# A change to a kernel

A Trainium2 kernel in raw Bass. Each change is traced through the code before it is run; then its result is given, and at the end why.

## The inputs

From the reference program:

~~~python
kernel_name = 'mk_sandwich_d1_jaxref_r4_9d0476'
~~~

The reference program's inputs, by name, type and shape:

~~~text
L0_attn_x: float32 [4, 1024, 256]
L0_attn_W_dq: float32 [64, 256]
L0_attn_W_uq: float32 [256, 64]
L0_attn_W_dkv: float32 [64, 256]
L0_attn_W_uk: float32 [256, 64]
L0_attn_W_uv: float32 [256, 64]
L0_attn_W_o: float32 [256, 256]
L0_ffn_Wg: float32 [256, 8]
L0_ffn_gamma: float32 [8, 256]
L0_ffn_beta: float32 [8, 256]
L0_ffn_W1: float32 [8, 256, 1024]
L0_ffn_b1: float32 [8, 1024]
L0_ffn_W2: float32 [8, 1024, 256]
L0_ffn_b2: float32 [8, 256]
~~~

## The kernel

This version passes the check below. Parts that the changes do not touch are left out, as marked.

~~~python
# ... lines 1 to 5 stand in the diff
F32 = mybir.dt.float32
F32R = mybir.dt.float32r
BF16 = mybir.dt.bfloat16
ALU = mybir.AluOpType
ACT = mybir.ActivationFunctionType
AX = mybir.AxisListType
P = 128
B, T, C = 4, 1024, 256
N = B * T
NH, HS, KVL = 16, 16, 64
CT = C // P
CH = 512
NCH = T // CH
TC = CH // P
TB = T // P
GH = 4
NG = NH // GH
KR = 3 * HS
KM = KR + 2
VW = HS + 1
LN_EPS = 1e-5
SCRATCH = "Internal"
def settle(eng, passed):
    eng.sem_inc(passed, 1)
class Store:
    def __init__(self, nc, ctx, tag):
        self.nc, self.ctx, self.tag = nc, ctx, tag
    def sb(self, name, shape, dt=F32):
        return self.ctx.enter_context(self.nc.sbuf_tensor(f"{self.tag}_{name}", shape, dt))
    def ps(self, name, shape, dt=F32):
# ... lines 36 to 42 stand in the diff
def add_slot(slots, s, g):
    slots["q"].append(s.sb(f"q{g}", [P, 2, T], F32R))
    slots["k"].append(s.sb(f"k{g}", [P, GH, T], F32R))
# ... lines 46 to 62 stand in the diff
        for dst, src in ((qg[rows[0]], q_hi), (kg[rows[0], e::2], k_hi), (qg[rows[1]], q_hi), (kg[rows[1], e::2], k_lo),
                         (qg[rows[2]], q_lo), (kg[rows[2], e::2], k_hi)):
# ... lines 65 to 72 stand in the diff
    with ExitStack() as ctx:
        s = Store(nc, ctx, "proj")
        ident = keep["ident"]
        hi = s.sb("hi", [P, 2, 4, CH], F32R)
        lo = s.sb("lo", [P, 2, 4, CH], F32R)
        v = s.sb("v", [P, 2, TC, NH, VW])
# ... lines 79 to 115 left out
        with nc.Block() as block:
            @block.sync
            def _(sp):
                for dst, src in ((ident[:], d["ident"]),
# ... lines 120 to 127 left out
                    sp.dma_start(dst, src).then_inc(w_in, 16)
# ... lines 129 to 132 left out
                def store(b):
                    for u in range(2):
                        c = b * 2 + u
                        cols = slice(u * CH, (u + 1) * CH)
                        for m, name in ((0, "qs"), (2, "ks")):
                            dst = d[name][bass.ds(b, 1)].rearrange("o k (m p) t -> (o k) p m t", p=P)
                            sp.wait_ge(hi_done, c * 4 + m + 2)
                            sp.dma_start(dst[0, :, :, cols], hi[:, u, m:m + 2].bitcast(F32)).then_inc(stored[u], 16)
                            sp.wait_ge(lo_done, c * 4 + m + 2 + 4)
                            sp.dma_start(dst[1, :, :, cols], lo[:, u, m:m + 2].bitcast(F32)).then_inc(stored[u], 16)
                        sp.wait_ge(v_kept, c * 4 + 4 + 2)
                        vs = d["vs"][bass.ds(b, 1)].rearrange("o p k w -> (o p) (k w)")
                        part = TC * NH * VW
# ... lines 146 to 151 left out
            def _(pool):
# ... lines 153 to 155 left out
                def deviation(c, u):
                    pool.wait_ge(mv_done, c * TC + TC)
# ... lines 158 to 163 left out
                for n, (dst, value) in enumerate(((mhalf[:], -0.5), (kvw[0:KVL], 0.0), (wuqT[KVL:P], 0.0),
                                                  (v[:, :, :, :, HS:VW], 1.0),
                                                  (slots["q"][0][:].bitcast(F32), 0.0))):
                    pool.memset(dst, value).then_inc(consts, 1)
# ... lines 168 to 178 left out
            def _(dve):
                def moments(c, u, n):
# ... lines 181 to 184 left out
                    dve.wait_ge(stats_done, c * TC + TC)
# ... lines 186 to 196 left out
                dve.memset(slots["k"][0][:].bitcast(F32), 0.0).then_inc(slots["init"][0], 1)
                dve.nop().then_inc(lo_done, 4)
# ... lines 199 to 205 left out
                dve.tensor_copy(kvw[KVL:P], psQ[KVL:P, 0:2, 0:C]).then_inc(kv_kept, 1)
                def body(b):
                    for u in range(2):
                        c = b * 2 + u
                        if exists(c + 2):
                            moments(c + 2, u, b + 2)
                        dve.wait_ge(stored[u], b * PER + 1)
                        for m in range(4):
                            dve.wait_ge(hi_done, c * 4 + m + 1)
                            dve.tensor_tensor(lo[:, u, m], psQ[:, m], hi[:, u, m], ALU.subtract).then_inc(lo_done, 1)
                        if exists(c + 2):
                            normalise(c + 2, u)
# ... lines 218 to 221 left out
            def _(act):
                act.nop().then_inc(z_kept, 1)
                act.nop().then_inc(v_kept, 2)
                for u in range(2):
                    act.nop().then_inc(stored[u], 1)
# ... lines 227 to 231 left out
                def body(b):
                    for u in range(2):
                        c = b * 2 + u
                        act.wait_ge(z_made, c + 1)
                        act.activation(z[:, u], psZ[:], ACT.Copy).then_inc(z_kept, 1)
                        if exists(c + 1):
                            keep_xT(c + 1, 1 - u)
                        act.wait_ge(stored[u], b * PER + 1)
                        for m in range(4):
                            act.wait_ge(qk_made, c * 4 + m + 1)
                            act.activation(hi[:, u, m], psQ[:, m], ACT.Copy).then_inc(hi_done, 1)
                            if m % 2 == 1:
                                act.wait_ge(v_made, c * 2 + m // 2 + 1)
                                for t in range(m - 1, m + 1):
                                    act.activation(v[:, u, t, :, 0:HS], psV[:, t % 2].rearrange("p (h w) -> p h w", h=NH),
                                                   ACT.Copy).then_inc(v_kept, 1)
                with act.Fori(0, B - 1) as b:
                    body(b)
                act.wait_ge(rows_stored, 32)
                for u in range(2):
# ... lines 252 to 258 stand in the diff
                def turn(c, u):
                    pe.wait_ge(xn_done, c + 1)
                    if not (isinstance(c, int) and c == 0):
                        pe.wait_ge(xT_kept, c)
                    for t in range(TC):
# ... lines 264 to 274 left out
                pe.matmul(psQ[KVL:P, 0, 0:C], amat[:], wdq[:], start=True, stop=True).then_inc(kv_made, 1)
                turn(0, 0)
                pe.wait_ge(kv_kept, 1)
                def body(b):
                    for u in range(2):
                        c = b * 2 + u
                        pe.wait_ge(xT_kept, c + 1)
                        pe.wait_ge(z_kept, c + 1)
                        for k in range(CT):
                            ins = pe.matmul(psZ[:], wz[:, k], xnT[:, u, k], start=(k == 0), stop=(k == CT - 1))
                        ins.then_inc(z_made, 1)
                        if exists(c + 1):
                            turn(c + 1, 1 - u)
                        pe.wait_ge(z_kept, c + 2)
                        for m in range(4):
                            pe.wait_ge(lo_done, c * 4 + m + 1)
                            w = wuqT[:, m * P:(m + 1) * P] if m < 2 else kvw[:, 0, (m - 2) * P:(m - 1) * P]
                            pe.matmul(psQ[:, m], w, z[:, u], start=True, stop=True).then_inc(qk_made, 1)
                            if m % 2 == 1:
                                pe.wait_ge(v_kept, c * 4 + (m - 1) + 2)
                                for t in range(m - 1, m + 1):
                                    ins = pe.matmul(psV[:, t % 2], z[:, u, t * P:(t + 1) * P], kvw[:, 1], start=True, stop=True)
                                ins.then_inc(v_made, 1)
                with pe.Fori(0, B - 1) as b:
                    body(b)
                body(B - 1)
# ... lines 301 to 308 stand in the diff
        out.append((heads, pieces))
    for e in range(2):
        add((e, e + 2), ((0, 0, P, 0), (4, CH, P, 8)))
    for e in range(2):
        add((e, e + 2), ((1, 0, 2 * P, 1),))
    for i in range(2, TB):
# ... lines 315 to 319 left out
        if i > 5:
            for h in range(GH):
                add((h,), ((i, CH, (i - 3) * P, 4 + i),))
    return out
UNITS = max_units()
# ... lines 325 to 351 stand in the diff
        ident, identb, future = keep["ident"], keep["identb"], keep["future"]
        y = keep["y"]
        pt = s.sb("pt", [P, NPT, GH, CH])
        raw = s.sb("raw", [P, HALF_W])
        raw_hi = s.sb("raw_hi", [P, HALF_W], F32R)
        for g in range(1, NSL):
            add_slot(slots, s, g)
        qg, kg, vg, loaded = slots["q"], slots["k"], slots["v"], slots["loaded"]
        pm = s.sb("pm", [P, 2, 2, GH, 2 * TB])
        mt = s.sb("mt", [GH * 2 * TB, P], F32R)
        ot = s.sb("ot", [P, CH])
# ... lines 363 to 369 stand in the diff
        m_in = [s.sem(f"m_in{g}") for g in range(NSL)]
        started, masked = s.sem("started"), s.sem("masked")
        st_made, ex_done, pv_done, ot_done, rec_done, y_done = (
            s.sem(n) for n in ("st_made", "ex_done", "pv_done", "ot_done", "rec_done", "y_done"))
        bank_made = [s.sem(f"bank_made{i}") for i in range(NBK)]
# ... lines 375 to 506 stand in the diff
                    if whole:
                        pe.matmul(out[:, 0:squares * P].rearrange("p (s k) -> p s k", k=P), identb[:],
                                  future[:, CH - P:CH].unsqueeze(1).to_broadcast([P, squares, P]), start=True, stop=False)
                    for n, (i, k0, keys, h) in enumerate(pieces_of):
                        diag = m not in MASKED and k0 + keys == (i + 1) * P and not whole
                        end = (n + 1) * keys
                        ins = pe.matmul(out[:, end - keys:end], qg[slot][:, h // 2, i * P:(i + 1) * P],
                                        kg[slot][:, h, k0:k0 + keys], start=not whole,
                                        stop=not diag and (not whole or n == squares - 1))
# ... lines 516 to 631 stand in the diff
                    place += TC * (place >= TC)
                    if m in MASKED:
                        return dve.tensor_tensor_reduce(src, src, future[:, CH - keys:CH], 1.0, LOWEST, ALU.add, ALU.max,
                                                        pm[:, g % 2, 0, h, place:place + 1])
                    if len(pieces) > 1:
                        return dve.tensor_reduce(pm[:, g % 2, 0, h:h + 3:2, 0:TB + TC + 1:TB + TC].rearrange("p h s -> p s h"),
                                                 src.rearrange("p (s h k) -> p s h k", h=2, k=keys), AX.X, ALU.max)
                    if len(heads) > 1:
# ... lines 640 to 681 stand in the diff
NT = K * N // XT + E
CAP = N + XT
MOE_EPS = 1e-6
ROW = C + 2
TILES = N // P
def route(nc, d, keep):
    with ExitStack() as ctx:
# ... lines 689 to 692 left out
        slot = s.sb("slot", [P, K, TILES], mybir.dt.uint32)
        gb = keep["gb"]
        w1, w2 = keep["w1_0"], keep["w2_0"]
# ... lines 696 to 708 left out
        before = s.sb("before", [P, P], BF16)
# ... lines 710 to 717 left out
        which = s.sb("which", [P, K, TB])
        pick = s.sb("pick", [P, K, TB, E])
        taken = s.sb("taken", [P, TB, E], BF16)
        part = s.sb("part", [P, E])
# ... lines 722 to 749 left out
        stat, aggr, rs, step = s.sem("stat"), s.sem("aggr"), s.sem("rs"), s.sem("step")
# ... lines 751 to 764 left out
        with nc.Block() as block:
            @block.sync
            def _(sp):
                for dst, src in ((wg[:], d["wg"].rearrange("(k p) e -> p k e", p=P)), (before[:], d["before"]),
                                 (ei[:], d["ei"]), (ti[:], d["ti"]), (gam[:, 0], d["gamma"]), (gam[:, 1], d["beta"]),
                                 (etile[:], d["etile"]), (home[:], d["home"])):
                    sp.dma_start(dst, src).then_inc(c_in, 16)
# ... lines 772 to 789 left out
            def _(pool):
# ... lines 791 to 824 left out
            def _(dve):
                dve.wait_ge(consts, 3)
                def moments(n, src, call):
                    settle(dve, keep["passed"])
                    for t in range(TB):
                        dve.bn_stats(stats[:, n, t], src(t)).then_inc(stat, 1)
# ... lines 831 to 849 left out
                def pick_experts(b):
                    n = 0
                    def then(ins):
                        nonlocal n
                        n += 1
                        ins.then_inc(step, 1)
                        dve.wait_ge(step, b * STEPS_B + (n + START))
# ... lines 857 to 873 left out
                    dve.nop().then_inc(picked, 1)
# ... lines 875 to 880 left out
                    dve.tensor_copy(slot[:, :, bass.ds(b * TB, TB)], slot_f[:]).then_inc(slots_in, 1)
# ... lines 882 to 884 left out
                    dve.nop().then_inc(counting, 1)
# ... lines 886 to 889 left out
                def body(b):
                    moments(0, lambda t: head_tile(b + 1, t), b * 3 + 2)
                    if not isinstance(b, int):
                        pick_experts(b - 1)
                    normalise(b, b * 3 + 1)
                    moments(2, lambda t: xb[:, t], b * 3 + 3)
                    residual(b + 1)
                    moments(1, lambda t: head_tile(b + 1, t), b * 3 + 4)
                body(0)
                dve.wait_ge(c_in, 16 * 8)
                dve.tensor_copy(xh[:, :, C], home[:, 0:TILES]).then_inc(homes, 1)
                dve.wait_ge(consts, 4)
                dve.tensor_copy(zeros[:, :, C], home[:, TILES:]).then_inc(homes, 1)
                dve.memset(total[:], 0.0).then_inc(step, 1)
                dve.tensor_scalar(efirst[:], ei[:], float(CAP), None, ALU.mult).then_inc(step, 1)
                dve.wait_ge(step, START)
# ... lines 906 to 912 left out
                def then(ins):
                    nonlocal n
                    n += 1
                    ins.then_inc(step, 1)
                    dve.wait_ge(step, n)
# ... lines 918 to 920 left out
                dve.nop().then_inc(pad_known, 1)
                dve.nop().then_inc(weights_in, 1)
# ... lines 923 to 945 left out
                dve.nop().then_inc(rows_known, 1)
# ... lines 947 to 950 left out
            def _(act):
                act.nop().then_inc(turn_kept, 2)
                act.nop().then_inc(xf_kept, 1)
# ... lines 954 to 959 left out
                def keep_batch(b, call):
# ... lines 961 to 971 left out
                    act.activation(xf[:, bass.ds(b * TB, TB), :], xb[:], ACT.Copy).then_inc(xf_kept, 1)
# ... lines 973 to 979 left out
                act.activation(wgt[:, 1], de[:], ACT.Exp).then_inc(exp_done, 1)
            @block.tensor
            def _(pe):
                pe.wait_ge(c_in, 16 * 8)
                pe.nop().then_inc(gated, 2)
# ... lines 985 to 1014 left out
def experts(nc, d, keep):
    with ExitStack() as ctx:
        s = Store(nc, ctx, "moe")
        ident, base, gb = keep["ident"], keep["base"], keep["gb"]
        w1 = [keep["w1_0"], [s.sb(f"w1{p}", [P, CT, F], F32R) for p in "hl"]]
        w2 = [keep["w2_0"], [s.sb(f"w2{p}", [P, FT, C], F32R) for p in "hl"]]
# ... lines 1021 to 1034 left out
        ps_o = [s.ps(f"ps_o{i}", [P, C]) for i in range(2)]
# ... lines 1036 to 1038 left out
        rows_in, turned, xg_done, xh_done, xl_done, h_made, hf_done, hh_done, hl_done, up_done, out_made, o_done, stored = (
            s.sem(n) for n in ("rows_in", "turned", "xg_done", "xh_done", "xl_done", "h_made", "hf_done", "hh_done", "hl_done",
# ... lines 1041 to 1063 left out
        def part(q):
            return range(ENDS[q], ENDS[q + 1])
        def attention(eng, q):
            for t in part(q):
# ... lines 1068 to 1070 left out
                eng.tensor_tensor(z, z, y[:, b * NG + 1:(b + 1) * NG + 1, t % TB, :], ALU.add).then_inc(done[q], 1)
        def firsts(eng):
            return [eng.value_load(base[0:1, e:e + 1], min_val=e, max_val=NT - E + e) for e in range(E + 1)]
        def each(eng, first, expert, tile, late=None):
# ... lines 1075 to 1080 left out
        with nc.Block() as block:
            @block.sync
            def _(sp):
# ... lines 1084 to 1086 left out
                def fetch(slots):
                    sp.dma_start(rows[:], slots).then_inc(rows_in, 16)
# ... lines 1089 to 1107 left out
                def tile(q, r, i):
                    ahead = tile_slots(i + 2)
# ... lines 1110 to 1112 left out
                def leave(q, r):
                    if q + 1 < E // 2:
                        sp.wait_ge(out_made, first[q * 2 + r + 1])
                        settle(sp, keep["passed"])
                        sp.wait_ge(o_done, first[q * 2 + r + 1] * 2 + 2)
                        settle(sp, keep["passed"])
                        fill(q + 1, r)
                first = firsts(sp)
                each(sp, first, lambda q, r: None, tile, leave)
                sp.wait_ge(rows_in, first[E] * 16 + 32)
                settle(sp, keep["passed"])
                sp.wait_ge(o_free, first[E] + 1)
# ... lines 1125 to 1136 left out
            def _(pool):
                def read_tag(n):
                    pool.wait_ge(rows_in, n * 16)
                    settle(pool, keep["passed"])
                    pool.tensor_copy(tag[:], rows[:, :, C:ROW]).then_inc(tagged, 1)
                pool.memset(mhalf[:], -0.5).then_inc(consts, 1)
                read_tag(1)
                def tile(q, r, i):
# ... lines 1145 to 1164 left out
                    pool.nop().then_inc(o_free, 1)
# ... lines 1166 to 1181 left out
            def _(pe):
                pe.nop().then_inc(up_done, 1)
                def turn(n):
                    pe.wait_ge(rows_in, n * 16)
# ... lines 1186 to 1212 left out
                def expert(q, r):
# ... lines 1214 to 1217 left out
            def _(act):
# ... lines 1219 to 1234 left out
                def expert(q, r):
# ... lines 1236 to 1246 left out
            def _(dve):
# ... lines 1248 to 1265 left out
                def expert(q, r):
# ... lines 1267 to 1289 left out
def build(nc, d):
    with ExitStack() as ctx:
# ... lines 1292 to 1296 left out
        with ExitStack() as inner:
            slots = {part: [] for part in ("q", "k", "v", "loaded", "init")}
# ... lines 1299 to 1314 left out
def kernel(**inputs):
# ... lines 1316 to 1337 left out
    for name in _INS:
        arrays[name] = np.ascontiguousarray(arrays[name])
        d[name] = nc.dram_tensor(f"in_{name}", arrays[name].shape, mybir.dt.from_np(arrays[name].dtype),
                                 kind="ExternalInput").ap()
    d["qs"] = nc.dram_tensor("qs", (B, 2, NH * HS, T), F32, kind=SCRATCH).ap()
    d["ks"] = nc.dram_tensor("ks", (B, 2, NH * HS, T), F32, kind=SCRATCH).ap()
    d["vs"] = nc.dram_tensor("vs", (B, P, TB, NH * VW), F32, kind=SCRATCH).ap()
    d["ws"] = nc.dram_tensor("ws", (E, 2, 2, P, HALF_W), F32, kind=SCRATCH).ap()
# ... lines 1346 to 1352 left out
~~~

## The check

Each version is built for the chip and then run in the instruction-level simulator with its race detector on. The run must end, and the outputs must be finite and agree with the reference within bounds. A version can fail by a data race, a semaphore race, a deadlock, NaN or inf, wrong values, a read of memory that it has not written, or a refusal by the build. The simulator fills memory that was never written with NaN and refuses most reads of bytes that still belong to an earlier tile. The race detector takes semaphore waits and drains, with what follows from them, as order. Queue order serves between TensorE's matmuls and transposes, except in the row-tile case below; on another engine it does not order a compute instruction's write after an earlier compute instruction's read, whatever the distance. It also counts as data races, when nothing orders them, two engines on one PSUM bank and 32-partition quadrant, reads included; two matmuls from different row tiles of one tiling mode into one bank and quadrant; and two Pool instructions in which different Q7 cores both read or both write the same 16 partitions, the cores being counted from each operand's start partition. A wait on an engine's compute instruction covers its earlier compute instructions. Most reads of SBUF or PSUM bytes last written under another tensor's name are refused, padding included.

## Change 1, to the kernel above

~~~diff
--- before.py
+++ after.py
@@ -1,5 +1,4 @@
 from contextlib import ExitStack
-from itertools import islice
 import numpy as np
 import concourse.bass as bass
 from concourse import mybir
@@ -36,7 +35,7 @@
         return self.ctx.enter_context(self.nc.psum_tensor(f"{self.tag}_{name}", shape, dt))
     def sem(self, name):
         return self.ctx.enter_context(self.nc.semaphore(f"{self.tag}_{name}"))
-NSL = NG
+NSL = 3
 E, F = 8, 1024
 HALF_W = C * F // P
 assert B * NG == 2 * E
@@ -46,17 +45,17 @@
     slots["v"].append(s.sb(f"v{g}", [P, TB, GH * VW]))
     slots["loaded"].append(s.sem(f"loaded{g}"))
     slots["init"].append(s.sem(f"init{g}"))
-LOADS = 16 * (2 * 6 + 3) // NSL
+LOADS = 16 * (2 * 6 + 3)
 ONES = 16 * 2
 def load_ones(sp, d, slots, slot):
     for e in range(2):
         sp.dma_start(slots["k"][slot][64 * e + KR:64 * e + KM, e::2, :].bitcast(F32), d["rows01"][1]
                      ).then_inc(slots["loaded"][slot], 16)
-def load_group(sp, d, slots, b, g):
-    slot = g % NSL
+def load_group(sp, d, slots, group):
+    b, g, slot = group // NG, group % NG, group % NSL
     loaded, qg, kg = slots["loaded"][slot], slots["q"][slot], slots["k"][slot]
-    qs, ks = (d[n][bass.ds(b + g // NG, 1)].rearrange("o k c t -> (o k) c t") for n in ("qs", "ks"))
-    heads = slice(g % NG * GH * HS, (g % NG + 1) * GH * HS)
+    qs, ks = (d[n][b] for n in ("qs", "ks"))
+    heads = slice(g * GH * HS, (g + 1) * GH * HS)
     q_hi, q_lo, k_hi, k_lo = (t[part, heads].rearrange("(p e c) t -> e c p t", e=2, c=HS) for t in (qs, ks) for part in range(2))
     for e in range(2):
         rows = [slice(64 * e + n * HS, 64 * e + (n + 1) * HS) for n in range(3)]
@@ -65,8 +64,8 @@
             sp.dma_start(dst.bitcast(F32), src[e]).then_inc(loaded, 16)
     for e in range(2):
         sp.dma_start(qg[64 * e + KR:64 * e + KM].bitcast(F32), d["rows01"][0]).then_inc(loaded, 16)
-    w = slice(g % NG * GH * VW, (g % NG + 1) * GH * VW)
-    sp.dma_start(slots["v"][slot][:], d["vs"][bass.ds(b + g // NG, 1)].rearrange("o p k w -> (o p) k w")[:, :, w]
+    w = slice(g * GH * VW, (g + 1) * GH * VW)
+    sp.dma_start(slots["v"][slot][:], d["vs"][b][:, :, w]
                  ).then_inc(loaded, 16)
 STORES = 16 * (4 + 1)
 def project(nc, d, keep, slots):
@@ -252,7 +251,7 @@
                     act.wait_ge(stored[u], PER + 1)
                 act.wait_ge(slots["init"][0], 1)
                 load_ones(act, d, slots, 0)
-                load_group(act, d, slots, 0, 0)
+                load_group(act, d, slots, 0)
                 body(B - 1)
             @block.tensor
             def _(pe):
@@ -301,8 +300,9 @@
 BLOCKS = [(c, j) for c in range(NCH) for j in range((c + 1) * TC)]
 STEPS = [(c, j, p) for c, j in BLOCKS for p in range(2)]
 NB, NS = len(BLOCKS), len(STEPS)
-NPT = 4
+NPT = 6
 DIAG = [n for n, (c, j) in enumerate(BLOCKS) if j >= c * TC]
+PASSES = {1: (-4, -3, -2, -1), 9: (0, 1, 2, 3), 13: (4, 5), 17: (6, 7)}
 def max_units():
     out = []
     def add(heads, pieces):
@@ -325,27 +325,51 @@
 NU = len(UNITS)
 MASKED = [m for m, (heads, ((i, k0, keys, _), *more)) in enumerate(UNITS)
           if len(heads) == 1 and k0 + keys == (i + 1) * P]
-HALF = NU // 4 * 2
 NBK = 3
 LOWEST = -3.0e38
+AHEAD = 16
+DEALT = ((1, 0), (1, 3), (1, 0), (1, 0), (1, 0), (2, 0), (2, 0), (1, 0), (1, 0), (1, 3), (1, 0), (1, 0),
+         (1, 0), (1, 2), (1, 0), (1, 0), (1, 0), (1, 2), (2, 0), (1, 0), (1, 0), (2, 0), (1, 0), (1, 0))
+DEALT_FIRST = ((0, 0),) * 8 + ((3, 0), (3, 3), (3, 0), (3, 0), (3, 0), (3, 3), (3, 0), (3, 0),
+                               (3, 0), (3, 3), (2, 0), (1, 0), (2, 0), (2, 0), (1, 0), (1, 0))
+DEALT_SECOND = ((1, 0), (1, 3), (1, 0), (2, 0), (2, 0), (2, 0), (2, 0), (1, 0), (1, 0), (1, 3), (2, 0), (1, 0),
+                (1, 0), (1, 2), (1, 0), (1, 0), (1, 0), (1, 2), (2, 0), (2, 0), (2, 0), (2, 0), (1, 0), (1, 0))
+OUT_STEPS = (7, 15)
 def unit_keys(m):
     heads, pieces = UNITS[m]
     return len(heads) * sum(keys for _, _, keys, _ in pieces)
-DEALT = ((1, 0), (1, 2), (1, 0), (2, 0), (2, 0), (1, 0), (2, 0), (0, 0), (2, 0), (1, 3), (1, 0), (2, 0),
-         (2, 0), (2, 0), (0, 0), (2, 0), (2, 0), (1, 0), (1, 0), (1, 0), (2, 0), (1, 1), (0, 0), (2, 0))
-assert sum(map(sum, DEALT)) == NU
-def bank_jobs():
-    work = iter([("unit", 1, m) for m in range(HALF, NU)] + [("unit", 2, m) for m in range(HALF)])
-    out = []
-    for k, (early, late) in enumerate(DEALT):
-        extra = {7: [("out", 0, 0)], 15: [("out", 0, 1)], 17: [("turn", 1, 0), ("turn", 1, 1)]}.get(k, [])
-        out.append((list(islice(work, early)) + extra, list(islice(work, late))))
-    return out
-class Step(list):
-    early = 0
-AFTER = bank_jobs()
-JOBS = sum(len(x) + len(y) for x, y in AFTER)
-assert JOBS % NBK == 0 and NB % NPT == 0
+class Step:
+    def __init__(self):
+        self.early, self.late = [], []
+    def all(self):
+        return self.early + self.late
+def all_jobs():
+    first = [(("unit", 0, m), m) for m in range(NU)] + [(("turn", 0, 0), NU)]
+    number = len(first)
+    units = [("unit", g, m) for g in range(1, GROUPS) for m in range(NU)]
+    groups = []
+    for g in range(GROUPS):
+        steps = []
+        for k, (early, late) in enumerate((DEALT_FIRST, DEALT_SECOND)[g] if g < 2 else DEALT):
+            step = Step()
+            steps.append(step)
+            for jobs, count in ((step.early, early), (step.late, late)):
+                for _ in range(count):
+                    if units and units[0][1] <= g + 2 and not (units[0][1] == g + 2 and units[0][2] >= AHEAD):
+                        jobs.append((units.pop(0), number))
+                        number += 1
+                if jobs is step.early:
+                    more = [("out", g, c) for c in range(2) if k == OUT_STEPS[c] and g + c > 0]
+                    more += [("turn", g + 1, 0)] if k == (20 if g == 0 else 16) and g + 1 < GROUPS else []
+                    for job in more:
+                        jobs.append((job, number))
+                        number += 1
+        groups.append(steps)
+    assert not units
+    return first, groups, (("out", GROUPS, 0), number)
+GROUPS = B * NG
+FIRST, DEAL, LAST = all_jobs()
+NUMBER = {job: n for job, n in [*FIRST, *(j for steps in DEAL for step in steps for j in step.all())]}
 def attend(nc, d, keep, slots):
     with ExitStack() as ctx:
         s = Store(nc, ctx, "att")
@@ -363,7 +387,6 @@
         sums = s.sb("sums", [P, 2, TC, GH, VW])
         rec = s.sb("rec", [P, 2, TC, GH])
         minus = s.sb("minus", [P, TC, GH])
-        onesb = s.sb("onesb", [1, CH], BF16)
         ps_s = [s.ps(f"ps_s{i}", [P, 2, CH]) for i in range(2)]
         ps_m = [s.ps(f"ps_m{i}", [P, CH]) for i in range(NBK)]
         ps_o = s.ps("ps_o", [P, CH])
@@ -375,132 +398,105 @@
         bank_read = [s.sem(f"bank_read{i}") for i in range(NBK)]
         raw_in, split_hi, split_lo, split_out = (s.sem(n) for n in ("raw_in", "split_hi", "split_lo", "split_out"))
         pm_done, nh_hi, nh_done = (s.sem(n) for n in ("pm_done", "nh_hi", "nh_done"))
-        def at(b, g, per, more):
-            return b * (NG * per) + (g * per + more)
-        def ahead(b, g, n):
-            return not isinstance(b, int) or b * NG + g + n < B * NG
-        first = [("unit", 0, m) for m in range(NU)] + [("unit", 1, m) for m in range(HALF)]
-        first[NU + 6:NU + 6] = [("turn", 0, 0), ("turn", 0, 1)]
-        def numbered(b):
-            out, n = [], len(first)
-            for g in range(NG):
-                steps = []
-                for k in range(NS):
-                    early, late = ([j for j in part if ahead(b, g, j[1])] for part in AFTER[k])
-                    steps.append(Step((j, n + i) for i, j in enumerate(early + late)))
-                    steps[-1].early = len(early)
-                    n += len(steps[-1])
-                out.append(steps)
-            return out, n
-        def turns(b, n):
-            return b * (JOBS * NG // NBK) + n // NBK
+        def made(n):
+            return bank_made[n % NBK], n // NBK + 1
+        def read(n):
+            return bank_read[n % NBK], n // NBK + 1
+        def group_in(g):
+            return loaded[g % NSL], ONES + (g // NSL + 1) * LOADS
+        def rows_in(g):
+            return m_in[g % NSL], (g // NSL + 1) * 64
         with nc.Block() as block:
             @block.sync
             def _(sp):
-                def max_rows(g, b, n):
-                    sp.wait_ge(bank_read[n % NBK], turns(b, n) + 1)
+                def max_rows(g):
+                    sp.wait_ge(*read(NUMBER["turn", g, 0]))
                     slot = g % NSL
                     for h in range(GH):
                         r = 64 * (h % 2) + KR
                         sp.dma_start(qg[slot][r:r + 2, h // 2, :].bitcast(F32).rearrange("k (t q) -> k t q", q=P),
                                      mt[h * 2 * TB:(h + 1) * 2 * TB, :].bitcast(F32)).then_inc(m_in[slot], 16)
-                def turn_job(steps):
-                    return next(n for step in steps for what, n in step if what == ("turn", 1, 0))
+                def fetch_raw(n):
+                    if n % 2 == 0:
+                        sp.dma_start(raw[:].rearrange("p (k f) -> p k f", k=CT),
+                                     d["w1"][n // 2].rearrange("(k p) f -> p k f", p=P)).then_inc(raw_in, 16)
+                    else:
+                        sp.dma_start(raw[:].rearrange("p (k c) -> p k c", c=C),
+                                     d["w2"][n // 2].rearrange("(k p) c -> p k c", p=P)).then_inc(raw_in, 16)
+                def keep_split(n):
+                    sp.wait_ge(split_lo, 2 * n + 2)
+                    sp.dma_start(d["ws"][n // 2, n % 2, 0], raw_hi[:].bitcast(F32)).then_inc(split_out, 16)
+                    sp.dma_start(d["ws"][n // 2, n % 2, 1], raw[:]).then_inc(split_out, 16)
+                    sp.wait_ge(split_out, 32 * n + 32)
+                    if n + 1 < GROUPS:
+                        fetch_raw(n + 1)
                 sp.wait_ge(slots["init"][2], 2)
                 load_ones(sp, d, slots, 2)
-                load_group(sp, d, slots, 0, 2)
-                def fetch_raw(expert, which):
-                    if which == 0:
-                        sp.dma_start(raw[:].rearrange("p (k f) -> p k f", k=CT),
-                                     d["w1"][bass.ds(expert, 1)].rearrange("o (k p) f -> (o p) k f", p=P)).then_inc(raw_in, 16)
-                    else:
-                        sp.dma_start(raw[:].rearrange("p (k c) -> p k c", c=C),
-                                     d["w2"][bass.ds(expert, 1)].rearrange("o (k p) c -> (o p) k c", p=P)).then_inc(raw_in, 16)
-                def keep_split(b, g):
-                    sp.wait_ge(split_lo, at(b, g, 2, 2))
-                    halves = d["ws"][bass.ds(b * (NG // 2) + g // 2, 1), g % 2]
-                    sp.dma_start(halves[0, 0], raw_hi[:].bitcast(F32)).then_inc(split_out, 16)
-                    sp.dma_start(halves[0, 1], raw[:]).then_inc(split_out, 16)
-                    sp.wait_ge(split_out, at(b, g, 32, 32))
-                    if ahead(b, g, 1):
-                        fetch_raw(b * (NG // 2) + (g + 1) // 2, (g + 1) % 2)
                 for u in range(2):
                     sp.wait_ge(keep["stored"][u], STORES * B + 1)
-                max_rows(0, 0, first.index(("turn", 0, 0)))
-                sp.wait_ge(slots["init"][3], 2)
-                load_ones(sp, d, slots, 3)
-                fetch_raw(0, 0)
-                def body(b):
-                    for g, steps in enumerate(numbered(b)[0]):
-                        if ahead(b, g, 3):
-                            sp.wait_ge(pv_done, at(b, g, NB, NPT))
-                            load_group(sp, d, slots, b, g + 3)
-                        if ahead(b, g, 1):
-                            max_rows(g + 1, b, turn_job(steps))
-                        keep_split(b, g)
-                with sp.Fori(0, B - 1) as b:
-                    body(b)
-                body(B - 1)
+                max_rows(0)
+                sp.wait_ge(*group_in(1))
+                load_group(sp, d, slots, 2)
+                fetch_raw(0)
+                for g in range(GROUPS):
+                    if 0 < g < GROUPS - 2:
+                        sp.wait_ge(pv_done, g * NB)
+                        load_group(sp, d, slots, g + 2)
+                    if g + 1 < GROUPS:
+                        max_rows(g + 1)
+                    keep_split(g)
             @block.gpsimd
             def _(pool):
-                pool.memset(onesb[:], 1.0).then_inc(started, 1)
                 pool.memset(minus[:], -1.0).then_inc(started, 1)
                 for g in range(1, NSL):
                     pool.memset(qg[g][:].bitcast(F32), 0.0).then_inc(slots["init"][g], 1)
                     pool.memset(kg[g][:].bitcast(F32), 0.0).then_inc(slots["init"][g], 1)
-                pool.wait_ge(started, 2)
-                def divide(b, g, c, n):
-                    pool.wait_ge(bank_read[n % NBK], turns(b, n) + 1)
-                    pool.wait_ge(y_done, at(b, g, 2, c + 1))
+                pool.wait_ge(started, 1)
+                def divide(g, c, n):
+                    pool.wait_ge(*read(n))
+                    if 2 * g + c > 2:
+                        pool.wait_ge(y_done, 2 * g + c - 2)
                     half = 1 - c
-                    dst = y[:, b * NG + g + c, half * TC:(half + 1) * TC, :].rearrange("p t (h w) -> p t h w", h=GH)
+                    dst = y[:, g + c, half * TC:(half + 1) * TC, :].rearrange("p t (h w) -> p t h w", h=GH)
                     got = sums[:, c]
                     pool.tensor_tensor(rec[:, c], got[:, :, :, HS], minus[:], ALU.pow).then_inc(rec_done, 1)
-                    pool.wait_ge(rec_done, at(b, g, 2, c + 1))
+                    pool.wait_ge(rec_done, 2 * g + c)
                     pool.tensor_tensor(dst, got[:, :, :, 0:HS], rec[:, c].unsqueeze(3).to_broadcast([P, TC, GH, HS]),
                                        ALU.mult).then_inc(y_done, 1)
-                def clear(b, g, blk):
+                def clear(g, blk):
                     c, j = BLOCKS[blk]
                     off = (j - c * TC) * P
-                    square = pt[:, blk % NPT, :, off:off + P]
-                    pool.wait_ge(ex_done, at(b, g, NS, 2 * blk + 2 + 2))
+                    square = pt[:, (g * NB + blk) % NPT, :, off:off + P]
+                    pool.wait_ge(ex_done, g * NS + 2 * blk + 2)
                     pool.affine_select(square, square, [[0, GH], [1, P]], ALU.is_ge, 0.0, base=0,
                                        channel_multiplier=-1).then_inc(masked, 1)
-                def split(b, g):
-                    pool.wait_ge(raw_in, at(b, g, 16, 16))
+                def split(g):
+                    pool.wait_ge(raw_in, 16 * g + 16)
                     for n in range(2):
                         part = slice(n * HALF_W // 2, (n + 1) * HALF_W // 2)
                         pool.tensor_copy(raw_hi[:, part], raw[:, part]).then_inc(split_hi, 1)
                     for n in range(2):
                         part = slice(n * HALF_W // 2, (n + 1) * HALF_W // 2)
-                        pool.wait_ge(split_hi, at(b, g, 2, n + 1))
+                        pool.wait_ge(split_hi, 2 * g + n + 1)
                         pool.tensor_tensor(raw[:, part].bitcast(F32R), raw[:, part], raw_hi[:, part], ALU.subtract
                                            ).then_inc(split_lo, 1)
-                for b in range(B):
-                    steps, after = numbered(b)
-                    for g in range(NG):
-                        for k, step in enumerate(steps[g]):
-                            if k == TB:
-                                split(b, g)
-                            if k % 2 == 1 and k // 2 in DIAG:
-                                clear(b, g, k // 2)
-                            for what, n in step:
-                                if what[0] == "out":
-                                    divide(b, g, what[2], n)
-                divide(B - 1, NG, 0, after)
+                for g, steps in enumerate(DEAL):
+                    for k, step in enumerate(steps):
+                        if k == TB:
+                            split(g)
+                        if k % 2 == 1 and k // 2 in DIAG:
+                            clear(g, k // 2)
+                        for what, n in step.all():
+                            if what[0] == "out":
+                                divide(g, what[2], n)
+                divide(GROUPS, 0, LAST[1])
             @block.tensor
             def _(pe):
-                pe.nop().then_inc(pv_done, NPT)
-                pe.wait_ge(started, 1)
-                pe.matmul(ps_o[:], onesb[:, 0:P], onesb[:], start=True, stop=True)
-                def free(b, n):
-                    if not (isinstance(b, int) and n < NBK):
-                        pe.wait_ge(bank_read[n % NBK], turns(b, n))
-                def unit(b, g, m, out):
+                def unit(g, m, out):
                     heads, pieces = UNITS[m]
                     slot = g % NSL
                     if m == 0:
-                        pe.wait_ge(loaded[slot], at(b, g // NSL * NSL, LOADS, NSL * LOADS + ONES))
+                        pe.wait_ge(*group_in(g))
                     pieces_of = [(i, k0, keys, h) for i, k0, keys, _ in pieces for h in heads]
                     squares = len(pieces_of)
                     whole = all(keys == P and k0 == i * P for i, k0, keys, _ in pieces_of)
@@ -516,116 +512,106 @@
                         if diag:
                             ins = pe.matmul(out[:, end - P:end], identb[:], future[:, CH - P:CH], start=False, stop=True)
                     return ins
-                def max_turn(b, g, half, out):
-                    if half == 1:
-                        return pe.nop()
-                    pe.wait_ge(nh_done, at(b, g, 1, 1))
+                def max_turn(g, _, out):
+                    pe.wait_ge(nh_done, g + 1)
                     settle(pe, keep["passed"])
                     return pe.transpose(out[0:GH * 2 * TB, 0:P], pm[:, g % 2, 1].rearrange("p h x -> p (h x)"), ident[:])
-                def turn_out(b, g, c, out):
-                    pe.wait_ge(ot_done, at(b, g, 2, c + 1))
+                def turn_out(g, c, out):
+                    pe.wait_ge(ot_done, 2 * g + c)
                     for t in range(TC):
                         ins = pe.transpose(out[:, t * P:(t + 1) * P], ot[:, t * P:(t + 1) * P], ident[:])
                     return ins
-                def jobs(b, g, todo):
-                    for (kind, more, m), n in todo:
-                        free(b, n)
+                def jobs(todo):
+                    for (kind, g, m), n in todo:
+                        if n >= NBK:
+                            pe.wait_ge(*read(n - NBK))
                         do = {"unit": unit, "turn": max_turn, "out": turn_out}[kind]
-                        do(b, g + more, m, ps_m[n % NBK]).then_inc(bank_made[n % NBK], 1)
-                def scores(b, g, k):
+                        do(g, m, ps_m[n % NBK]).then_inc(bank_made[n % NBK], 1)
+                def scores(g, k):
                     c, j, p = STEPS[k]
                     slot, out = g % NSL, ps_s[k % 2]
                     if k == 0:
-                        pe.wait_ge(m_in[slot], at(b, g // NSL * NSL, 16, 64))
-                    pe.wait_ge(ex_done, at(b, g, NS, k + 1))
+                        pe.wait_ge(*rows_in(g))
+                    if g * NS + k > 1:
+                        pe.wait_ge(ex_done, g * NS + k - 1)
                     off = max(0, (j - c * TC) * P)
                     for e in range(2):
                         ins = pe.matmul(out[:, e, off:CH], kg[slot][:, 2 * p + e, j * P:(j + 1) * P],
                                         qg[slot][:, p, c * CH + off:(c + 1) * CH], start=True, stop=True)
                     ins.then_inc(st_made, 1)
-                def values(b, g, blk):
+                def values(g, blk):
                     c, j = BLOCKS[blk]
                     slot = g % NSL
                     if blk in DIAG:
-                        pe.wait_ge(masked, at(b, g, len(DIAG), DIAG.index(blk) + 1))
+                        pe.wait_ge(masked, g * len(DIAG) + DIAG.index(blk) + 1)
                     else:
-                        pe.wait_ge(ex_done, at(b, g, NS, 2 * blk + 2 + 2))
-                    if j == 0:
-                        pe.wait_ge(ot_done, at(b, g, 2, 1 + c))
+                        pe.wait_ge(ex_done, g * NS + 2 * blk + 2)
+                    if j == 0 and g + c > 0:
+                        pe.wait_ge(ot_done, 2 * g + c)
                     off = max(0, (j - c * TC) * P)
                     for h in range(GH):
                         ins = pe.matmul(ps_o[32 * h:32 * h + VW, off:CH], vg[slot][:, j, h * VW:(h + 1) * VW],
-                                        pt[:, blk % NPT, h, off:CH], start=(j == 0), stop=(j == (c + 1) * TC - 1))
+                                        pt[:, (g * NB + blk) % NPT, h, off:CH], start=(j == 0), stop=(j == (c + 1) * TC - 1))
                     ins.then_inc(pv_done, 1)
-                jobs(0, 0, [(what, n) for n, what in enumerate(first)])
-                def body(b):
-                    for g, steps in enumerate(numbered(b)[0]):
-                        for k in range(NS):
-                            scores(b, g, k)
-                            jobs(b, g, steps[k][:steps[k].early])
-                            if k % 4 == 1:
-                                for blk in (k // 2 - 2, k // 2 - 1):
-                                    if blk >= 0:
-                                        values(b, g, blk)
-                                    elif b + g > 0:
-                                        values(b, g - 1, NB + blk)
-                            jobs(b, g, steps[k][steps[k].early:])
-                for b in range(B):
-                    body(b)
-                for blk in (NB - 2, NB - 1):
-                    values(B - 1, NG - 1, blk)
-                jobs(B - 1, NG, [(("out", 0, 0), numbered(B - 1)[1])])
+                def values_pass(g, k):
+                    for blk in PASSES[k]:
+                        if blk >= 0:
+                            values(g, blk)
+                        elif g > 0:
+                            values(g - 1, NB + blk)
+                jobs(FIRST)
+                for g, steps in enumerate(DEAL):
+                    for k, step in enumerate(steps):
+                        scores(g, k)
+                        jobs(step.early)
+                        if k in PASSES:
+                            values_pass(g, k)
+                        jobs(step.late)
+                values_pass(GROUPS, 1)
+                jobs([LAST])
             @block.scalar
             def _(act):
-                act.nop().then_inc(ex_done, 2)
-                act.nop().then_inc(y_done, 2)
                 act.wait_ge(slots["init"][1], 2)
                 load_ones(act, d, slots, 1)
-                load_group(act, d, slots, 0, 1)
-                def fill_mt(b, g, half, n, at_b):
-                    act.wait_ge(bank_made[n % NBK], turns(at_b, n) + 1)
-                    if half == 1:
-                        act.nop().then_inc(bank_read[n % NBK], 1)
-                        return
-                    if not (isinstance(b, int) and b * NG + g == 0):
-                        act.wait_ge(m_in[(g - 1) % NSL], at(b, (g - 1) // NSL * NSL, 16, 64))
+                load_group(act, d, slots, 1)
+                def fill_mt(g, n):
+                    act.wait_ge(*made(n))
+                    if g > 0:
+                        act.wait_ge(*rows_in(g - 1))
                     act.activation(mt[:], ps_m[n % NBK][0:GH * 2 * TB, 0:P], ACT.Copy).then_inc(bank_read[n % NBK], 1)
-                def keep_out(b, g, c):
-                    act.wait_ge(pv_done, at(b, g, NB, NPT + TC * c))
+                def keep_out(g, c):
+                    act.wait_ge(pv_done, g * NB + TC * c)
                     act.activation(ot[:], ps_o[:], ACT.Copy).then_inc(ot_done, 1)
-                def keep_sums(b, g, c, n):
-                    act.wait_ge(bank_made[n % NBK], turns(b, n) + 1)
-                    act.wait_ge(y_done, at(b, g, 2, c + 1))
+                def keep_sums(g, c, n):
+                    act.wait_ge(*made(n))
+                    if 2 * g + c > 2:
+                        act.wait_ge(y_done, 2 * g + c - 2)
                     got = ps_m[n % NBK][:].rearrange("p (t h w) -> p t h w", t=TC, h=GH)
                     act.activation(sums[:, c], got[:, :, :, 0:VW], ACT.Copy).then_inc(bank_read[n % NBK], 1)
-                for n, (kind, _, half) in enumerate(first):
-                    if kind == "turn":
-                        fill_mt(0, 0, half, n, 0)
-                def body(b):
-                    for g, steps in enumerate(numbered(b)[0]):
-                        for k, (c, j, p) in enumerate(STEPS):
-                            blk = k // 2
-                            act.wait_ge(st_made, at(b, g, NS, k + 1))
-                            act.wait_ge(pv_done, at(b, g, NB, blk + 1))
-                            off = max(0, (j - c * TC) * P)
-                            act.activation(pt[:, blk % NPT, 2 * p:2 * p + 2, off:CH], ps_s[k % 2][:, :, off:CH],
-                                           ACT.Exp, scale=HS ** -0.5).then_inc(ex_done, 1)
-                            if k == 2:
-                                keep_out(b, g, 0)
-                            if k == 10:
-                                keep_out(b, g, 1)
-                            for what, n in steps[k]:
-                                if what[0] == "turn":
-                                    fill_mt(b, g + 1, what[2], n, b)
-                                if what[0] == "out":
-                                    keep_sums(b, g, what[2], n)
-                for b in range(B):
-                    body(b)
-                keep_out(B, 0, 0)
-                keep_sums(B - 1, NG, 0, numbered(B - 1)[1])
+                fill_mt(0, NUMBER["turn", 0, 0])
+                for g, steps in enumerate(DEAL):
+                    for k, (c, j, p) in enumerate(STEPS):
+                        blk = g * NB + k // 2
+                        act.wait_ge(st_made, g * NS + k + 1)
+                        if blk >= NPT:
+                            act.wait_ge(pv_done, blk - NPT + 1)
+                        off = max(0, (j - c * TC) * P)
+                        act.activation(pt[:, blk % NPT, 2 * p:2 * p + 2, off:CH], ps_s[k % 2][:, :, off:CH],
+                                       ACT.Exp, scale=HS ** -0.5).then_inc(ex_done, 1)
+                        if k == 2 and g > 0:
+                            keep_out(g, 0)
+                        if k == 10:
+                            keep_out(g, 1)
+                        for what, n in steps[k].all():
+                            if what[0] == "turn":
+                                fill_mt(what[1], n)
+                            if what[0] == "out":
+                                keep_sums(g, what[2], n)
+                keep_out(GROUPS, 0)
+                keep_sums(GROUPS, 0, LAST[1])
             @block.vector
             def _(dve):
-                def unit(b, g, m, src):
+                def unit(g, m, src):
                     heads, pieces = UNITS[m]
                     _, _, keys, place = pieces[0]
                     h, src = heads[0], src[:, 0:unit_keys(m)]
@@ -640,42 +626,36 @@
                         return dve.tensor_reduce(pm[:, g % 2, 0, h:h + 3:2, place],
                                                  src.rearrange("p (h k) -> p h k", k=keys), AX.X, ALU.max)
                     return dve.tensor_reduce(pm[:, g % 2, 0, h, place:place + 1], src, AX.X, ALU.max)
-                def negate(b, g, n, at_b, stage):
+                def negate(g, stage):
                     top, high, low = pm[:, g % 2, 0], pm[:, g % 2, 1, :, 0:TB], pm[:, g % 2, 1, :, TB:2 * TB]
                     if stage == 0:
-                        for i in range(n - NBK, n):
-                            dve.wait_ge(bank_read[i % NBK], turns(at_b, i) + 1)
+                        for m in range(NU - NBK, NU):
+                            dve.wait_ge(*read(NUMBER["unit", g, m]))
                         dve.tensor_reduce(top[:, :, TC:TB], top[:, :, TB:2 * TB].rearrange("p h (k t) -> p h t k", k=2), AX.X,
                                           ALU.max).then_inc(pm_done, 1)
                     elif stage == 1:
-                        dve.wait_ge(pm_done, at(b, g, 1, 1))
+                        dve.wait_ge(pm_done, g + 1)
                         dve.tensor_reduce(high.bitcast(F32R), top[:, :, 0:TB].unsqueeze(3), AX.X, ALU.max, negate=True
                                           ).then_inc(nh_hi, 1)
                     else:
-                        dve.wait_ge(nh_hi, at(b, g, 1, 1))
+                        dve.wait_ge(nh_hi, g + 1)
                         pair = pm[:, g % 2, :, :, 0:TB].rearrange("p k h t -> p h t k")
                         dve.tensor_reduce(low, pair, AX.X, ALU.add, negate=True).then_inc(nh_done, 1)
-                def job(b, g, what, n):
-                    kind, more, m = what
-                    bank = n % NBK
-                    if kind != "unit":
-                        return
-                    dve.wait_ge(bank_made[bank], turns(b, n) + 1)
-                    unit(b, g + more, m, ps_m[bank]).then_inc(bank_read[bank], 1)
-                    if m < 3 and not (isinstance(b, int) and b * NG + g + more == 0):
-                        negate(b, g + more - 1, n, b, m)
-                    if m == NU - 1 and not ahead(b, g + more, 1):
-                        for stage in range(3):
-                            negate(b, g + more, n + 1, b, stage)
-                for n, what in enumerate(first):
-                    job(0, 0, what, n)
-                def body(b):
-                    for g, steps in enumerate(numbered(b)[0]):
-                        for k in range(NS):
-                            for what, n in steps[k]:
-                                job(b, g, what, n)
-                for b in range(B):
-                    body(b)
+                def jobs(todo):
+                    for (kind, g, m), n in todo:
+                        if kind != "unit":
+                            continue
+                        dve.wait_ge(*made(n))
+                        unit(g, m, ps_m[n % NBK]).then_inc(bank_read[n % NBK], 1)
+                        if m < 3 and g > 1:
+                            negate(g - 1, m)
+                        if m == NU - 1 and g in (0, GROUPS - 1):
+                            for stage in range(3):
+                                negate(g, stage)
+                jobs(FIRST)
+                for steps in DEAL:
+                    for step in steps:
+                        jobs(step.all())
 K = 2
 FT = F // P
 XT = 256
~~~

### Trace

1. Hunks in order.
   - The `islice` import goes.
   - `NSL` goes from `NG` (4) to 3: slots q/k/v, `loaded`, `init`, `m_in`.
   - `LOADS` becomes 240, and `load_group` takes a flat group number.
   - `project` calls `load_group(act, d, slots, 0)`.
   - `NPT` goes 4→6 (the `pt` ring), and `PASSES` is new.
   - `HALF` and the old `DEALT` go. `AHEAD`, three deal tables, `OUT_STEPS`, `all_jobs`, `FIRST/DEAL/LAST` and `NUMBER` come in, which set the order over the three `ps_m` banks.
   - `onesb` goes.
   - sync: unrolled loads, max rows and weight splits (`m_in`, `raw_in`, `split_*`).
   - Pool: `onesb` memset removed, `started` now 1; `divide`, `clear`, `split` get flat counts.
   - PE: `pe.nop()` on `pv_done` and the `ps_o` ones matmul are removed; waits recounted.
   - Act: nops on `ex_done` and `y_done` are removed; `keep_out(0,0)` is skipped.
   - DVE: `negate` and `jobs` rewritten.

2. Space. Slot 3 is gone: q 8 KiB, k 16 KiB, v 8·68·4 = 2176 B. `pt` grows by 2·8 KiB = 16 KiB. The net is a decrease. PSUM stays at 4 + 3 + 1 = 8 banks.

3. Load counts. One load is 12 head DMAs + 2 row DMAs + 1 v DMA = 15, times 16 = 240, equal to `LOADS`. `group_in(1)` asks for 32 + 240 = 272 on slot 1, and group 15 (slot 0) for 32 + 6·240; slot 0 receives groups 0, 3, ..., 15, six loads. These agree.

4. Is slot reuse safe? At g=1 sync waits `pv_done >= 12` and loads group 3 into slot 0; 12 is the last `values` of group 0, and PE finished that group's units and scores before it. At g=13 it waits 156 and loads group 15. The last reader is covered by `sp.wait_ge(pv_done, g * NB)`.

5. The `pt` ring. Blocks run 0..191. Step k=12 of group 0 is block 6 and waits `pv_done >= 1`; the pass at k=9 supplies 4. Step k=22 (block 11) waits 6, supplied by the pass at k=13. Group 1, k=0 (block 12) waits 7 and k=2 (block 13) waits 8, both from k=17. k=4 (block 14) waits 9, from the pass at k=1. No stall here.

6. Nop removal. `scores` waits `ex_done >= g*24+k-1` beyond the first two steps, so `ps_s[k%2]` was read by step k-2. Division i=2g+c waits `y_done >= i-2`; `rec_done >= i` matches the i-th increment, which begins at i=1. Consistent.

7. The removed matmul `pe.matmul(ps_o[:], onesb[:, 0:P], onesb[:], ...)`: what did it write, and who reads those bytes? It wrote all 128 partitions × 512 columns of `ps_o`. The printed code of `attend` has one other writer, `values`, into `ps_o[32 * h:32 * h + VW, off:CH]`. With VW = 17 that is partitions 0..16, 32..48, 64..80, 96..112. Partitions 17..31, 49..63, 81..95 and 113..127 now have no writer.

8. The reader is `act.activation(ot[:], ps_o[:], ACT.Copy)`, all 128 partitions. The first call is `keep_out(0, 1)` at g=0, k=10, behind `pv_done >= 4`; the pass at k=9 supplies blocks 0..3. Skipping `keep_out(0,0)` only moves the first read later. Could anything else fill the gap rows? A matmul with 17 stationary columns changes `has_written` over its quadrant, but the Trainium skill's page "PSUM — Partial Sum Buffer" says the data of inactive partitions stays untouched. The contents are therefore either never written or those of a projection-phase tensor such as `psQ` or `psV`, whose names differ. Both are unwritten or foreign bytes for `att_ps_o`. `keep_sums` later selects only columns 0:VW, but that comes after the full read and does not protect it. This is a fault, certain on every schedule.

9. The job order. How many units are there? The old assertion `sum(map(sum, DEALT)) == NU` gives 21 for its first line and 17 for its second: NU = 38. With the two outs and two turns that is 42 jobs, divisible by NBK = 3 as the old assertion required.

10. Group 0: `DEALT_FIRST` sums to 30 + 18 = 48: 38 units of group 1 and m=0..9 of group 2. `turn(1)` at k=20 follows 44 units, the last being (2, m=5); DVE runs `negate(1, 2)` at (2, m=2). That one closes.

11. Group 1: 28 units of group 2 remain. `DEALT_SECOND` runs 1,5,6,8,10,12,14,15,16,20,22,23,24,27,28,29, and 30 after the early part of k=16. So 30 - 28 = 2 units of group 3 (m=0,1) precede `("turn", 2, 0)`. `max_turn(2)` does `pe.wait_ge(nh_done, g + 1)`, that is 3. The third `nh_done` increment comes from `negate(2, 2)`, which DVE reaches only after unit (3, 2). PE issues that unit behind the waiting turn. PE waits on DVE and DVE on `made(n)` of a later PE job: a hang at group 1, k=16.

12. Is this general? At g=2, 91 units have been dealt, so 23 of group 3 remain; `DEALT` reaches 27 by k=16, which puts 4 units of group 4 ahead. The turn closes there. Only group 1 is short, by one unit.

13. Remaining: `fill_mt(g)` waits `rows_in(g - 1)` before rewriting `mt`; `pm` alternates by g%2, and units of group g+2 start after `negate(g)`'s stages in DVE order, but their ordering after the PE transpose of `pm[g%2, 1]` concerns the other half, `pm[..., 0, ...]`, so those writes do not meet it. Weight splits go one at a time behind `split_out >= 32n+32`.

14. Ranking. Two faults are certain. The full `ps_o` read comes in group 0 at k=10; the hang comes in group 1 at k=16, later in the run. The forecast is a refusal of the ScalarE copy from `ps_o`, whose partitions 17..31 and their like no longer have a writer under that name, with the deadlock waiting behind it.

Verdict before the run: it reads memory that it has not written, or goes out of bounds (chance of passing: 3 in 100).

### Result

The version read memory that it had not written, or went out of bounds.

~~~text
RuntimeError: Attempt to read data for psum tensor att_ps_o (id: 10) accessed memory that's potentially conflicting with
  - proj_psV (line 35, 
~~~

## Trying a fix

Steps 7 and 8 found it: the cut message's `att_ps_o` conflict with `proj_psV` is the full `ps_o` copy over rows the removed ones matmul alone filled. That writer must return. Step 11's hang needs `turn(2)` behind unit (3, 2), so it moves to k=17.

~~~diff
--- before.py
+++ after.py
@@ -361,5 +361,5 @@
                 if jobs is step.early:
                     more = [("out", g, c) for c in range(2) if k == OUT_STEPS[c] and g + c > 0]
-                    more += [("turn", g + 1, 0)] if k == (20 if g == 0 else 16) and g + 1 < GROUPS else []
+                    more += [("turn", g + 1, 0)] if k == {0: 20, 1: 17}.get(g, 16) and g + 1 < GROUPS else []
                     for job in more:
                         jobs.append((job, number))
@@ -388,4 +388,5 @@
         rec = s.sb("rec", [P, 2, TC, GH])
         minus = s.sb("minus", [P, TC, GH])
+        onesb = s.sb("onesb", [1, CH], BF16)
         ps_s = [s.ps(f"ps_s{i}", [P, 2, CH]) for i in range(2)]
         ps_m = [s.ps(f"ps_m{i}", [P, CH]) for i in range(NBK)]
@@ -448,9 +449,10 @@
             @block.gpsimd
             def _(pool):
+                pool.memset(onesb[:], 1.0).then_inc(started, 1)
                 pool.memset(minus[:], -1.0).then_inc(started, 1)
                 for g in range(1, NSL):
                     pool.memset(qg[g][:].bitcast(F32), 0.0).then_inc(slots["init"][g], 1)
                     pool.memset(kg[g][:].bitcast(F32), 0.0).then_inc(slots["init"][g], 1)
-                pool.wait_ge(started, 1)
+                pool.wait_ge(started, 2)
                 def divide(g, c, n):
                     pool.wait_ge(*read(n))
@@ -493,4 +495,6 @@
             @block.tensor
             def _(pe):
+                pe.wait_ge(started, 1)
+                pe.matmul(ps_o[:], onesb[:, 0:P], onesb[:], start=True, stop=True)
                 def unit(g, m, out):
                     heads, pieces = UNITS[m]
~~~

The matmul writes all 128 partitions and 512 columns of `ps_o` before any `values`, and `pv_done` carries it to the copy. `onesb` adds 1 KiB against a net saving. At group 1, k=17, the early part reaches 31 units, so (3, 2) precedes the turn and `negate(2, 2)` can run. `NUMBER` follows the moved turn on every engine. The rest risk is a race in the recounted waits that the refusal hid; none shows in the printed lines. Chance of passing: 87 in 100.

The patched version passed the check.

The run confirms that both changes together pass the check; the patched version was not run on a chip. It cures both faults: the gap rows get a real writer, and the turn comes after the unit that it needs. Neither of the two repairs was tested alone. It gives up the removal of `onesb`, and the turn of group 2 comes one step later. A VectorE memset of `ps_o`, with a wait, is another place. The forecast's "on every engine" is false of `NUMBER`: TensorE and Pool take `n` from `FIRST`, `DEAL` and `LAST`.

## Why change 1 failed

The deciding rule is the check's own: most reads of bytes last written under another tensor's name are refused, padding included, and this copy's is one of them. Before the change, the ones matmul ahead of every `values` met it.

For this read, only the checker objects (not run): finite projection results would sit in the gap rows, the transpose puts them in columns of their own, and `keep_sums` takes only `0:VW`.

The second fault rests on another rule: a wait in an in-order queue must not need a later job of that queue. It would stop a chip as well (not run).

The trace in hindsight. The forecast was right. Steps 7 and 8 decided it, and the result settles step 8's open choice between never written and foreign bytes in favour of foreign ones.

The count of step 11 holds when recounted. The first run stopped before that point, so the hang itself was never run.

To carry over. When a change drops an initial full write of an on-chip tensor, compare the bytes that the remaining instructions write with those that each later instruction reads. When it re-deals jobs across queues, count whether the unit that triggers a producer comes before the job that waits on it.
